# A change to a kernel

A Trainium2 kernel in Tile for eight cores. Each change is traced through the code before it is run; then its result is given, and at the end why.

## The reference

~~~python
import numpy as np
import jax
import jax.numpy as jnp
def _softmax(x, axis=-1):
    return jax.nn.softmax(x, axis=axis)
def _gelu(x):
    return jax.nn.gelu(x, approximate=True)
def _silu(x):
    return jax.nn.silu(x)
def _sigmoid(x):
    return jax.nn.sigmoid(x)
def _layernorm(x, axis=-1, eps=1e-05):
    m = jnp.mean(x, axis=axis, keepdims=True)
    v = jnp.var(x, axis=axis, keepdims=True)
    return (x - m) / jnp.sqrt(v + eps)
def _scatter_add(tgt, idx, src, axis=0):
    return tgt.at[idx].add(src)
def _segment_sum(src, seg, n):
    return jax.ops.segment_sum(src, seg, n)
kernel_name = 'mk_seq_postln_d1_jaxref_r8_ab09dc'
def setup_float32(seed: int=0):
    np.random.seed(seed)
    _w = jnp.asarray
    def _L0_attn_setup():
        import jax, jax.numpy as jnp
        import numpy as np
        EPS = 1e-06
        H = 16
        def rmsnorm(x, w):
            return x * jax.lax.rsqrt(jnp.mean(x * x, axis=-1, keepdims=True) + EPS) * w
        def l2norm(x):
            return x * jax.lax.rsqrt(jnp.sum(x * x, axis=-1, keepdims=True) + EPS)
        def delta_rule(q, k, v, beta):
            B, S, Hh, dk = q.shape
            dv = v.shape[-1]
            qt = jnp.moveaxis(q, 1, 0)
            kt = jnp.moveaxis(k, 1, 0)
            vt = jnp.moveaxis(v, 1, 0)
            bt = jnp.moveaxis(beta, 1, 0)
            def step(Sm, inp):
                qi, ki, vi, bi = inp
                Sk = jnp.einsum('bhkv,bhk->bhv', Sm, ki)
                upd = ki[..., :, None] * (vi - Sk)[..., None, :]
                Sm = Sm + bi[..., None, None] * upd
                oi = jnp.einsum('bhkv,bhk->bhv', Sm, qi)
                return (Sm, oi)
            S0 = jnp.zeros((B, Hh, dk, dv), q.dtype)
            _, out = jax.lax.scan(step, S0, (qt, kt, vt, bt))
            return jnp.moveaxis(out, 0, 1)
        key = jax.random.key(0)
        ks = jax.random.split(key, 12)
        B, S, D, F = (2, 256, 128, 512)
        std = 0.02
        inp = {'hidden_states': jax.random.normal(ks[0], (B, S, D), jnp.float32), 'Wq': jax.random.normal(ks[1], (D, D), jnp.float32) * std, 'Wk': jax.random.normal(ks[2], (D, D), jnp.float32) * std, 'Wv': jax.random.normal(ks[3], (D, D), jnp.float32) * std, 'Wb': jax.random.normal(ks[4], (D, H), jnp.float32) * std, 'Wo': jax.random.normal(ks[5], (D, D), jnp.float32) * std, 'ln1': jnp.ones((D,), jnp.float32), 'ln2': jnp.ones((D,), jnp.float32), 'Wg': jax.random.normal(ks[6], (D, F), jnp.float32) * std, 'Wu': jax.random.normal(ks[7], (D, F), jnp.float32) * std, 'Wd': jax.random.normal(ks[8], (F, D), jnp.float32) * std}
        return inp
    _L0_attn_in = _L0_attn_setup()
    def _L0_ffn_setup():
        import jax, jax.numpy as jnp
        import numpy as np
        FP8_MAX = 448.0
        key = jax.random.key(0)
        k_x, k_w, k_b = jax.random.split(key, 3)
        B, S, IN, OUT = (4, 1024, 128, 128)
        x = jax.random.normal(k_x, (B, S, IN), dtype=jnp.float32)
        w_fp32 = jax.random.normal(k_w, (OUT, IN), dtype=jnp.float32)
        weight_fp8 = w_fp32.astype(jnp.float8_e4m3fn).astype(jnp.float32)
        bias = jax.random.normal(k_b, (OUT,), dtype=jnp.float32)
        input_scale = jnp.ones((1,), dtype=jnp.float32)
        weight_scale = jnp.ones((1,), dtype=jnp.float32)
        return {'x': x, 'weight_fp8': weight_fp8, 'bias': bias, 'input_scale': input_scale, 'weight_scale': weight_scale}
    _L0_ffn_in = _L0_ffn_setup()
    _d = {'L0_attn_hidden_states': _L0_attn_in['hidden_states'], 'L0_attn_Wq': _L0_attn_in['Wq'], 'L0_attn_Wk': _L0_attn_in['Wk'], 'L0_attn_Wv': _L0_attn_in['Wv'], 'L0_attn_Wb': _L0_attn_in['Wb'], 'L0_attn_Wo': _L0_attn_in['Wo'], 'L0_attn_ln1': _L0_attn_in['ln1'], 'L0_attn_ln2': _L0_attn_in['ln2'], 'L0_attn_Wg': _L0_attn_in['Wg'], 'L0_attn_Wu': _L0_attn_in['Wu'], 'L0_attn_Wd': _L0_attn_in['Wd'], 'L0_ffn_weight_fp8': _L0_ffn_in['weight_fp8'], 'L0_ffn_bias': _L0_ffn_in['bias'], 'L0_ffn_input_scale': _L0_ffn_in['input_scale'], 'L0_ffn_weight_scale': _L0_ffn_in['weight_scale']}
    _x0 = _d['L0_attn_hidden_states']
    _d['L0_attn_hidden_states'] = jax.random.normal(jax.random.fold_in(jax.random.key(0), 1), (16, 512, 128), dtype=_x0.dtype)
    del _x0
    return _d
def reference_float32(L0_attn_hidden_states, L0_attn_Wq, L0_attn_Wk, L0_attn_Wv, L0_attn_Wb, L0_attn_Wo, L0_attn_ln1, L0_attn_ln2, L0_attn_Wg, L0_attn_Wu, L0_attn_Wd, L0_ffn_weight_fp8, L0_ffn_bias, L0_ffn_input_scale, L0_ffn_weight_scale):
    def _L0_attn_ref(hidden_states, Wq, Wk, Wv, Wb, Wo, ln1, ln2, Wg, Wu, Wd):
        import jax, jax.numpy as jnp
        import numpy as np
        EPS = 1e-06
        H = 16
        def rmsnorm(x, w):
            return x * jax.lax.rsqrt(jnp.mean(x * x, axis=-1, keepdims=True) + EPS) * w
        def l2norm(x):
            return x * jax.lax.rsqrt(jnp.sum(x * x, axis=-1, keepdims=True) + EPS)
        def delta_rule(q, k, v, beta):
            B, S, Hh, dk = q.shape
            dv = v.shape[-1]
            qt = jnp.moveaxis(q, 1, 0)
            kt = jnp.moveaxis(k, 1, 0)
            vt = jnp.moveaxis(v, 1, 0)
            bt = jnp.moveaxis(beta, 1, 0)
            def step(Sm, inp):
                qi, ki, vi, bi = inp
                Sk = jnp.einsum('bhkv,bhk->bhv', Sm, ki)
                upd = ki[..., :, None] * (vi - Sk)[..., None, :]
                Sm = Sm + bi[..., None, None] * upd
                oi = jnp.einsum('bhkv,bhk->bhv', Sm, qi)
                return (Sm, oi)
            S0 = jnp.zeros((B, Hh, dk, dv), q.dtype)
            _, out = jax.lax.scan(step, S0, (qt, kt, vt, bt))
            return jnp.moveaxis(out, 0, 1)
        B, S, D = hidden_states.shape
        dk = D // H
        x = rmsnorm(hidden_states, ln1)
        q = l2norm(jax.nn.silu(x @ Wq).reshape(B, S, H, dk))
        k = l2norm(jax.nn.silu(x @ Wk).reshape(B, S, H, dk))
        v = jax.nn.silu(x @ Wv).reshape(B, S, H, dk)
        beta = jax.nn.sigmoid(x @ Wb)
        o = delta_rule(q, k, v, beta).reshape(B, S, D)
        h = hidden_states + o @ Wo
        y = rmsnorm(h, ln2)
        h = h + jax.nn.silu(y @ Wg) * (y @ Wu) @ Wd
        return h
    def _L0_ffn_ref(x, weight_fp8, bias, input_scale, weight_scale):
        import jax, jax.numpy as jnp
        import numpy as np
        FP8_MAX = 448.0
        x_q = jnp.clip(x / input_scale, -FP8_MAX, FP8_MAX)
        x_dq = x_q.astype(jnp.float8_e4m3fn).astype(x.dtype) * input_scale
        w_dq = weight_fp8 * weight_scale
        out = jnp.einsum('bsi,oi->bso', x_dq, w_dq) + bias
        return out
    x = L0_attn_hidden_states
    x = _layernorm(x + _L0_attn_ref(x, L0_attn_Wq, L0_attn_Wk, L0_attn_Wv, L0_attn_Wb, L0_attn_Wo, L0_attn_ln1, L0_attn_ln2, L0_attn_Wg, L0_attn_Wu, L0_attn_Wd), axis=-1)
    x = _layernorm(x + _L0_ffn_ref(x, L0_ffn_weight_fp8, L0_ffn_bias, L0_ffn_input_scale, L0_ffn_weight_scale), axis=-1)
    return x
_drawn_inputs = setup_float32
def setup_float32(seed=0):
    import zlib
    import numpy as np
    out = dict(_drawn_inputs(seed))
    spreads = {'L0_attn_ln1': (1.0, 0.6), 'L0_attn_ln2': (1.0, 0.6)}
    factors = {'L0_attn_Wq': 3.12,
     'L0_attn_Wk': 3.108,
     'L0_attn_Wv': 3.086,
     'L0_attn_Wb': 8.0,
     'L0_attn_Wo': 3.096,
     'L0_attn_Wg': 3.544,
     'L0_attn_Wu': 3.528,
     'L0_attn_Wd': 3.534}
    for name, (base, spread) in spreads.items():
        noise = np.random.default_rng([zlib.crc32(name.encode()), seed]).standard_normal(out[name].shape)
        drawn = base * np.exp(spread * noise) if base else spread * noise
        out[name] = jnp.asarray(drawn.astype(out[name].dtype))
    for name, factor in factors.items():
        out[name] = (out[name] * factor).astype(out[name].dtype)
    return out
def setup_inputs():
    return {k: jnp.asarray(v).astype(jnp.bfloat16) for k, v in setup_float32(0).items()}
def reference(**inputs):
    out = reference_float32(**{k: v.astype(jnp.float32) for k, v in inputs.items()})
    return jax.tree.map(lambda v: v.astype(jnp.bfloat16), out)
~~~

## The kernel

This version passes the check below. Lines that stand in the diff are not repeated here, as marked.

~~~python
import ml_dtypes
import numpy as np
from concourse import mybir
import concourse.bass as bass
OP = mybir.AluOpType
AF = mybir.ActivationFunctionType
AX = mybir.AxisListType
PE, ACT, DVE, POOL = (getattr(mybir.EngineType, n) for n in ("PE", "Activation", "DVE", "Pool"))
BF = mybir.dt.bfloat16
FH = mybir.dt.float16
F32 = mybir.dt.float32
# ... lines 12 to 18 stand in the diff
PN = 120 * C
QN = 144 * C
def input_shard_spec():
    return {"L0_attn_hidden_states": (("core_a", "core_b", "hbm"), None, None)}
def _consts():
    p = np.arange(128)
    eye = np.eye(128, dtype=np.float32)
    blk = (p[:, None] // 8 == p[None, :] // 8).astype(np.float32)
    i4 = (p[:, None] % 32 == np.arange(32)[None, :]).astype(np.float32)
    sm = ((p[:, None] // 8) % 4 == np.arange(32)[None, :] // 8).astype(np.float32)
    pm = (p[:, None] // 32 == np.arange(128)[None, :] // 32).astype(np.float32)
    cm = (p[:, None] % 8 == np.arange(8)[None, :]).astype(np.float32)
    ck = np.repeat(cm, 128, axis=1)
    qm = (p[:, None] // 32 == np.arange(4)[None, :]).astype(np.float32)
    first = np.concatenate([eye, blk, i4, sm, pm, -eye], 1)
    return first.astype(ml_dtypes.bfloat16), ck.astype(ml_dtypes.bfloat16), np.concatenate([cm, qm], 1)
def kernel(tc, ins, outs):
    nc = tc.nc
    ve, sc, pe, gp, sy = nc.vector, nc.scalar, nc.tensor, nc.gpsimd, nc.sync
    i = {k.replace("L0_", ""): v for k, v in ins.items()}
    cmat, cmask, cvec = _consts()
    cmat_d, cmask_d, cvec_d = (nc.inline_tensor(a, name=n) for a, n in ((cmat, "cmat"), (cmask, "cmask"), (cvec, "cvec")))
    with tc.sbuf_pool(name="sb", bufs=1) as sb, tc.sbuf_pool(name="wk", bufs=2) as wk, \
            tc.psum_pool(name="mm", bufs=4) as pmm, tc.psum_pool(name="big", bufs=1) as pbig:
        def tl(name, shape, dt=FH, tag=None):
            return sb.tile(shape, dt, name=name, tag=tag or name)
        def mm(dt=F32):
            return pmm.tile([128, 512], dt, name="mm", tag="mm")
# ... lines 47 to 54 stand in the diff
        gp.dma_start(out=CB[:], in_=cmat_d[:, :])
        def load(name, shape, src, eng, dt=BF):
            t = tl(name, shape, dt)
            eng.dma_start(out=t[:], in_=src)
            return t
        wk_ = load("wk_", [128, 128], i["attn_Wk"][:, :], sy)
        ln1 = load("ln1", [128, 1], i["attn_ln1"][:].unsqueeze(1), gp)
        wq = load("wq", [128, 128], i["attn_Wq"][:, :], sy)
        wb = load("wb", [128, 16], i["attn_Wb"][:, :], gp)
        wv = load("wv", [128, 128], i["attn_Wv"][:, :], sy)
        CV = load("CV", [128, 12], cvec_d[:, :], sy, F32)
        CK = load("CK", [128, 1024], cmask_d[:, :], sy)
        ln2 = load("ln2", [128, 1], i["attn_ln2"][:].unsqueeze(1), sy)
        wo = load("wo", [128, 128], i["attn_Wo"][:, :], sy)
        wg = load("wg", [128, 512], i["attn_Wg"][:, :], sy)
        wu = load("wu", [128, 512], i["attn_Wu"][:, :], sy)
        wd = load("wd", [128, 4, 128], i["attn_Wd"].rearrange("(j p) d -> p j d", p=128), sy)
        w8 = load("w8", [128, 128], i["ffn_weight_fp8"][:, :], sy)
        bias = load("bias", [128, 128], i["ffn_bias"][:].unsqueeze(0).to_broadcast([128, 128]), sy)
        isc = load("isc", [128, 1], i["ffn_input_scale"][:].unsqueeze(0).to_broadcast([128, 1]), sy)
        wsc = load("wsc", [128, 1], i["ffn_weight_scale"][:].unsqueeze(0).to_broadcast([128, 1]), sy)
        def const(name, v, n=1):
            t = tl(name, [128, n], F32)
            ve.memset(t[:], v)
            return t
        eps6, half, warm = const("eps6", 1e-6), const("half", -0.5, 4), const("warm", 0.0)
        sc.activation(warm[:], eps6[:], AF.Sqrt)
        hot = tl("hot", [128, 512], BF)
        ve.memset(hot[:], 0.0)
        spin = mm()
        for _ in range(10):
            pe.matmul(spin[:], lhsT=hot[:, :128], rhs=hot[:], start=True, stop=True)
        l1f, l2f, isf, iinv, osc = (tl(n, [128, 1], F32) for n in ("l1f", "l2f", "isf", "iinv", "osc"))
        CH = tl("CH", [128, 576])
        ve.tensor_copy(CH[:], CB[:])
        CKH = tl("CKH", [128, 8, 128])
        idh, oneh, i4h, smh = CH[:, 0:128], CH[:, 128:256], CH[:, 256:288], CH[:, 288:320]
        padm, nidh = CH[:, 320:448].rearrange("p (g k) -> p g k", g=4), CH[:, 448:576]
        idb, oneb = CB[:, 0:128], CB[:, 128:256]
        ve.tensor_copy(l1f[:], ln1[:])
        wbx = tl("wbx", [128, 16, 8], BF)
        w8T = tl("w8T", [128, 128], BF)
        def late_params():
            gp.tensor_copy(CKH[:].rearrange("p c d -> p (c d)"), CK[:])
            ve.tensor_copy(l2f[:], ln2[:])
            ve.tensor_copy(isf[:], isc[:])
            ve.reciprocal(iinv[:], isf[:])
            ve.tensor_tensor(osc[:], isf[:], wsc[:], OP.mult)
            pw = mm(BF)
            pe.transpose(pw[:, 0:128], w8[:], idb)
            sc.copy(w8T[:], pw[:, 0:128])
        def rsqrt(out, v, eps, scale, n, name):
            u = tl(name, [128, n], F32)
# ... lines 108 to 324 stand in the diff
            sc.copy(U[:], ou[:, 0])
            yield
# ... lines 327 to 333 stand in the diff
                if k % 2:
# ... lines 335 to 341 stand in the diff
            for j in range(2):
                pe.matmul(ph[:, 128 * j:128 * j + 128], lhsT=oT[:, j], rhs=wo[:], start=(j == 0), stop=True, skip_group_check=True)
            h = j2(buf("h"))
            ve.tensor_tensor(h, j2(ph[:, :256]), xs, OP.add)
            ss, r2 = tl(f"ssh{b}{hh}", [128, 2], F32), tl(f"r2{b}{hh}", [128, 2], F32)
            for j in range(2):
                sqx = wk.tile([128, 128], BF, name="sqx")
                sc.activation(sqx[:], h[:, j, :], AF.Square, accum_out=ss[:, j:j + 1])
            yield
            rsqrt(r2[:], ss[:], 1e-6, 1.0 / 128, 2, f"r2u{b}{hh}")
            hx = j2(buf("hx"))
            gp.tensor_tensor(hx, h, xs, OP.add)
            yield
            y = j2(buf("y"))
            pt = mm(FH)
            for j in range(2):
                sc.activation(y[:, j, :], h[:, j, :], AF.Copy, scale=r2[:, j:j + 1])
                pe.transpose(pt[:, 128 * j:128 * j + 128], y[:, j, :], idh)
            yT = buf("yT")
            sc.activation(yT, pt[:, :256], AF.Copy, scale=l2f[:])
            yield
            a = buf("a").rearrange("p (f t) -> p f t", f=4)
            for f in range(4):
                pg = mm()
                pe.matmul(pg[:, :256], lhsT=wg[:, 128 * f:128 * f + 128], rhs=yT, start=True, stop=True)
                pe.matmul(pg[:, 256:], lhsT=wu[:, 128 * f:128 * f + 128], rhs=yT, start=False, stop=True, skip_group_check=True)
                sg = wk.tile([128, 256], F32, name="sg", tag=f"sg{b}")
                sc.activation(sg[:], pg[:, :256], AF.Silu)
                ve.tensor_tensor(a[:, f, :], pg[:, 256:], sg[:], OP.mult)
                yield
            pd = mm()
            for j in range(2):
                for f in range(4):
                    pe.matmul(pd[:, 128 * j:128 * j + 128], lhsT=a[:, f, 128 * j:128 * j + 128], rhs=wd[:, f, :],
                              start=(j == 0 and f == 0), stop=True, skip_group_check=True)
            z = j2(buf("z"))
            ve.tensor_tensor(z, j2(pd[:, :256]), hx, OP.add)
            yield
            def moments(z, name, inv=None):
                st, mv, rs, nm = (tl(f"{name}{q}{b}{hh}", [128, 2] + n, F32) for q, n in (("st", [6]), ("mv", [2]), ("rs", []), ("nm", [])))
                for j in range(2):
                    ve.bn_stats(st[:, j, :], z[:, j, :])
                for j in range(2):
                    ve.bn_aggr(mv[:, j, :], st[:, j, :])
                rsqrt(rs[:], mv[:, :, 1], 1e-5, 1.0, 2, f"{name}u{b}{hh}")
                if inv is not None:
                    ve.tensor_scalar(rs[:], rs[:], inv, None, OP.mult)
                ve.scalar_tensor_tensor(nm[:], mv[:, :, 0], -1.0, rs[:], OP.mult, OP.mult)
                return rs, nm
            rs, nm = moments(z, "l1", iinv[:])
            yield
            x1 = j2(buf("x1"))
            for j in range(2):
                sc.activation(x1[:, j, :], z[:, j, :], AF.Identity, scale=rs[:, j:j + 1], bias=nm[:, j:j + 1])
            xc, ex, xq = buf("xc"), buf("ex"), buf("xq")
            ve.tensor_scalar(xc, buf("x1"), 448.0, -448.0, OP.min, OP.max)
            ve.tensor_scalar(ex.bitcast(I32), xc.bitcast(I32), 0x7F800000, None, OP.bitwise_and)
            ve.tensor_scalar(ex, ex, 2.0 ** -6, 1.5 * 2.0 ** 20, OP.max, OP.mult)
            ve.tensor_tensor(xc, xc, ex, OP.add)
            ve.tensor_tensor(xq, xc, ex, OP.subtract)
            xb1 = j2(buf("xb1"))
            gp.tensor_scalar(xb1, x1, isf[:], 0.0, OP.mult, OP.add)
            gp.tensor_tensor(xb1, xb1, bias[:].unsqueeze(1).to_broadcast([128, 2, 128]), OP.add)
            yield
            pt = mm(FH)
            for j in range(2):
                pe.transpose(pt[:, 128 * j:128 * j + 128], xq[:, 128 * j:128 * j + 128], idh)
            xqT = buf("xqT")
            sc.copy(xqT, pt[:, :256])
            po = mm()
            for j in range(2):
                pe.matmul(po[:, 128 * j:128 * j + 128], lhsT=xqT[:, 128 * j:128 * j + 128], rhs=w8T[:],
                          start=(j == 0), stop=True, skip_group_check=True)
            z2 = j2(buf("z2"))
            ve.scalar_tensor_tensor(z2, j2(po[:, :256]), osc[:], xb1, OP.mult, OP.add)
            yield
            rs, nm = moments(z2, "l2")
            yield
            for j in range(2):
# ... lines 421 to 427 stand in the diff
                cc.wait_inc(recv, 16, acquire=[ev[:]])
            for b in range(NB):
                (sy if b else sc).dma_start(out=ov[hh, b], in_=ev[:, :, 256 * b:256 * b + 256])
        def run(gens):
            gens = list(gens)
            while gens:
# ... lines 434 to 500 stand in the diff
        gather(1)
~~~

## The check

Each version is built for the chip and then run in the instruction-level simulator with its race detector on. The run must end, and the outputs must be finite and agree with the reference within bounds. A version can fail by a data race, a semaphore race, a deadlock, NaN or inf, wrong values, a read of memory that it has not written, or a refusal by the build. The simulator fills memory that was never written with NaN and refuses most reads of bytes that still belong to an earlier tile. Tile gives a tile its slot at its first write; tiles of one tag take their slots in the order in which the code first writes them, while other ready work may be reordered; a deadlock over slots is found when the kernel is built.

## Change 1, to the kernel above

~~~diff
--- before.py
+++ after.py
@@ -12,7 +12,7 @@
 I32 = mybir.dt.int32
 NB = 2
 T = 16
-C = 64
+C = 32
 CB_ = 32
 POFF = [sum((15 - r) * C for r in range(s)) for s in range(16)]
 QOFF = [sum(2 * (16 - 2 * r) * C for r in range(s)) for s in range(9)]
@@ -47,8 +47,8 @@
         def bank(k, shape):
             return pbig.tile(shape, F32, name="big", tag=f"big{k}")
         x = tl("x", [128, 2, NB, 2, 128], BF)
-        xv = i["attn_hidden_states"].rearrange("b (h p j) d -> b p h (j d)", h=2, j=2)
-        xo = lambda b: x[:, :, b].rearrange("p h j d -> p h (j d)")
+        xv = i["attn_hidden_states"].rearrange("b (h p j) d -> h p b (j d)", h=2, j=2)
+        xo = lambda h: x[:, h].rearrange("p b j d -> p b (j d)")
         sy.dma_start(out=xo(0), in_=xv[0])
         sc.dma_start(out=xo(1), in_=xv[1])
         CB = tl("CB", [128, cmat.shape[1]], BF)
@@ -108,217 +108,231 @@
             ve.tensor_scalar(u[:], v, scale, eps, OP.mult, OP.add)
             gp.tensor_tensor(out, u[:], half[:, :n], OP.pow)
         fl = lambda a: a.rearrange("p t c -> p (t c)")
-        part = lambda a, b: a.rearrange("p t (h b c) -> p b t h c", h=2, b=NB)[:, b]
-        own = lambda a: a.rearrange("p (t h c) -> p t h c", t=T, h=2)
-        X, K = tl("X", [128, T, 3, C]), tl("K", [128, T, C])
-        vs, nb_ = tl("vs", [128, T, C], tag="s0"), tl("nb", [128, T, C], tag="s1")
-        nk, r2k, rq = tl("nk", [128, T, C], tag="s2"), tl("r2k", [128, T, C], F32, tag="s3"), tl("rq", [128, T, C])
-        V, c_ = tl("V", [128, T, C], tag="s4"), tl("c", [128, T, C], F32)
-        PK, GK = tl("PK", [128, PN], tag="PK"), tl("GK", [128, PN], tag="GK")
-        PQ, GQ = tl("PQ", [128, QN], tag="PQ"), tl("GQ", [128, QN])
-        for k in range(8):
-            o = QOFF[k] + (16 - 2 * k) * C
-            gp.memset(PQ[:, o:o + C], 0.0)
-        ss, r1 = tl("ss", [128, 4, NB], F32), tl("r1", [128, 4, NB], F32)
-        last = {}
-        def squares(b):
+        un = lambda a: a.rearrange("p (t c) -> p t c", t=T)
+        ss, r1 = tl("ss", [128, 2, 4], F32), tl("r1", [128, 2, 4], F32)
+        last, xts = {}, {}
+        def two(name, shape, dt=FH, tag=None):
+            return [tl(f"{name}{hh}", shape, dt, (tag or name) + str(hh)) for hh in range(2)]
+        X, K = two("X", [128, T, 3, C]), two("K", [128, T, C])
+        vs, nb_, nk, rq, V = (two(n, [128, T, C]) for n in ("vs", "nb", "nk", "rq", "V"))
+        r2k, c_ = (two(n, [128, T, C], F32) for n in ("r2k", "c"))
+        PK, GK, PQ, GQ = two("PK", [128, PN]), two("GK", [128, PN]), two("PQ", [128, QN]), two("GQ", [128, QN])
+        kt, km = two("kt", [128, 4, 128]), two("km", [128, 4, 8, 128])
+        wt, ut, um = two("wt", [128, 4, 128]), two("ut", [128, 4, 128]), two("um", [128, 4, 8, 128])
+        S4 = two("S4", [128, C, 32])
+        for hh in range(2):
+            for k in range(8):
+                o = QOFF[k] + (16 - 2 * k) * C
+                gp.memset(PQ[hh][:, o:o + C], 0.0)
+        def squares(hh):
             for j in range(4):
-                xj = x[:, j // 2, b, j % 2, :]
                 sqx = wk.tile([128, 128], BF, name="sqx")
-                sc.activation(sqx[:], xj, AF.Square, accum_out=ss[:, j, b:b + 1])
-            sc.activation(r1[:, :, b], ss[:, :, b], AF.Sqrt, bias=eps6[:], scale=1.0 / 128)
-            ve.reciprocal(r1[:, :, b], r1[:, :, b])
-        def front(b):
-            xh = tl(f"xh{b}", [128, 4, 128])
+                sc.activation(sqx[:], x[:, hh, j // 2, j % 2, :], AF.Square, accum_out=ss[:, hh, j:j + 1])
+            if hh:
+                rsqrt(r1[:, hh], ss[:, hh], 1e-6, 1.0 / 128, 4, "r1u")
+            else:
+                sc.activation(r1[:, hh], ss[:, hh], AF.Sqrt, bias=eps6[:], scale=1.0 / 128)
+                ve.reciprocal(r1[:, hh], r1[:, hh])
+        def front(hh):
+            xh = tl(f"xh{hh}", [128, 4, 128])
             pt = mm(FH)
-            xt = tl(f"xt{b}", [128, T, CB_])
-            for h in range(2):
-                for j in (2 * h, 2 * h + 1):
-                    ve.tensor_scalar(xh[:, j, :], x[:, h, b, j % 2, :], r1[:, j, b:b + 1], None, OP.mult)
+            xt = xts[hh] = tl(f"xt{hh}", [128, T, C])
+            for b in range(NB):
+                for j in (2 * b, 2 * b + 1):
+                    ve.tensor_scalar(xh[:, j, :], x[:, hh, b, j % 2, :], r1[:, hh, j:j + 1], None, OP.mult)
                     pe.transpose(pt[:, 128 * j:128 * j + 128], xh[:, j, :], idh)
-                ve.tensor_scalar(xt[:, :, 16 * h:16 * h + 16].rearrange("p (q j) c -> p j c q", j=2),
-                                 pt[:, 256 * h:256 * h + 256].rearrange("p (j c q) -> p j c q", j=2, q=8),
+                ve.tensor_scalar(xt[:, :, 16 * b:16 * b + 16].rearrange("p (q j) c -> p j c q", j=2),
+                                 pt[:, 256 * b:256 * b + 256].rearrange("p (j c q) -> p j c q", j=2, q=8),
                                  l1f[:], None, OP.mult)
             yield
-            def proj(w, o, f, sc_=1.0):
+            def proj(w, o, f, sc_=1.0, xt=xt):
                 p = mm()
                 pe.matmul(p[:], lhsT=w, rhs=fl(xt[:]), start=True, stop=True)
-                sc.activation(o, own(p[:]), f, scale=sc_)
+                sc.activation(o, un(p[:]), f, scale=sc_)
             def norm(s_):
                 sq = wk.tile([128, 512], BF, name="sq", tag="sq")
-                ve.tensor_tensor(own(sq[:]), s_, s_, OP.mult)
+                ve.tensor_tensor(un(sq[:]), s_, s_, OP.mult)
                 p = mm()
                 pe.matmul(p[:], lhsT=oneb, rhs=sq[:], start=True, stop=True)
-                rt = wk.tile([128, 512], F32, name="rt", tag=f"rt{b}")
+                rt = wk.tile([128, 512], F32, name="rt", tag="rt")
                 sc.activation(rt[:], p[:], AF.Ln, bias=eps6[:])
                 return rt
-            proj(wk_[:], part(K[:], b), AF.Silu)
-            yield
-            proj(wq[:], part(X[:, :, 2, :], b), AF.Silu)
-            yield
-            proj(wv[:], part(vs[:], b), AF.Silu)
-            yield
-            th = tl(f"th{b}", [128, 512])
-            proj(wbx[:].rearrange("p h d -> p (h d)"), own(th[:]), AF.Tanh, 0.5)
-            last[b] = ve.tensor_scalar(part(nb_[:], b), own(th[:]), -0.5, -0.5, OP.mult, OP.add)
-            yield
-            rtk = norm(part(K[:], b))
-            yield
-            rtq = norm(part(X[:, :, 2, :], b))
-            yield
-            sc.activation(part(r2k[:], b), own(rtk[:]), AF.Exp, scale=-1.0)
-            yield
-            sc.activation(part(nk[:], b), own(rtk[:]), AF.Exp, scale=0.5)
-            yield
-            sc.activation(part(rq[:], b), own(rtq[:]), AF.Exp, scale=-0.5)
-            yield
-        def pk_row(r, eng):
+            proj(wk_[:], K[hh][:], AF.Silu)
+            yield
+            proj(wv[:], vs[hh][:], AF.Silu)
+            yield
+            th = tl(f"th{hh}", [128, 512])
+            proj(wbx[:].rearrange("p h d -> p (h d)"), un(th[:]), AF.Tanh, 0.5)
+            last[hh] = ve.tensor_scalar(nb_[hh][:], un(th[:]), -0.5, -0.5, OP.mult, OP.add)
+            yield
+            if hh:
+                for q in range(2):
+                    proj(wq[:], X[q][:, :, 2, :], AF.Silu, xt=xts[q])
+                    yield
+            rtk = norm(K[hh][:])
+            yield
+            if hh:
+                rtq = []
+                for q in range(2):
+                    rtq.append(norm(X[q][:, :, 2, :]))
+                    yield
+            sc.activation(r2k[hh][:], un(rtk[:]), AF.Exp, scale=-1.0)
+            yield
+            sc.activation(nk[hh][:], un(rtk[:]), AF.Exp, scale=0.5)
+            yield
+            if hh:
+                for q in range(2):
+                    sc.activation(rq[q][:], un(rtq[q][:]), AF.Exp, scale=-0.5)
+                    yield
+        def pk_row(hh, r, eng):
             m = 15 - r
-            eng.tensor_tensor(PK[:, POFF[r]:POFF[r] + m * C].rearrange("p (t c) -> p t c", c=C), K[:, r + 1:, :],
-                              K[:, r, :].unsqueeze(1).to_broadcast([128, m, C]), OP.mult)
+            eng.tensor_tensor(PK[hh][:, POFF[r]:POFF[r] + m * C].rearrange("p (t c) -> p t c", c=C), K[hh][:, r + 1:, :],
+                              K[hh][:, r, :].unsqueeze(1).to_broadcast([128, m, C]), OP.mult)
         def gram(P, G, k):
+            n = min(512, G.shape[1] - k)
             p = mm()
-            pe.matmul(p[:], lhsT=oneh, rhs=P[:, k:k + 512], start=True, stop=True)
-            sc.copy(G[:, k:k + 512], p[:])
-        def pq_row(r):
+            pe.matmul(p[:, :n], lhsT=oneh, rhs=P[:, k:k + n], start=True, stop=True)
+            sc.copy(G[:, k:k + n], p[:, :n])
+        def pq_row(hh, r):
             m = T - r
             o = QOFF[r // 2] + (r % 2) * (m + 2) * C
-            gp.tensor_tensor(PQ[:, o:o + m * C].rearrange("p (t c) -> p t c", c=C), X[:, r:, 2, :],
-                             K[:, r, :].unsqueeze(1).to_broadcast([128, m, C]), OP.mult)
-        def by_tokens(o, src, j0, n):
+            gp.tensor_tensor(PQ[hh][:, o:o + m * C].rearrange("p (t c) -> p t c", c=C), X[hh][:, r:, 2, :],
+                             K[hh][:, r, :].unsqueeze(1).to_broadcast([128, m, C]), OP.mult)
+        def by_tokens(o, src):
             kj = wk.tile([128, 4, T, 8], FH, name="kj")
-            ve.tensor_copy(kj[:, :n], src[:, :, 8 * j0:8 * (j0 + n)].rearrange("p t (j c) -> p j t c", c=8))
+            ve.tensor_copy(kj[:], src.rearrange("p t (j c) -> p j t c", c=8))
             pt = mm(FH)
-            for j in range(n):
+            for j in range(4):
                 pe.transpose(pt[:, 128 * j:128 * j + 128], kj[:, j].rearrange("p t c -> p (t c)"), idh)
-            sc.copy(o[:, j0:j0 + n].rearrange("p j d -> p (j d)"), pt[:, :128 * n])
-        kt, km = tl("kt", [128, 8, 128]), tl("km", [128, 8, 8, 128])
-        fill = [(c, 0) for c in range(8)]
-        def mask_kp(j):
-            gp.tensor_tensor(km[:, j], kt[:, j, :].unsqueeze(1).to_broadcast([128, 8, 128]), CKH[:], OP.mult)
-        def mask_k(c, h):
-            ve.tensor_scalar(km[:, 4 * h:4 * h + 4, c, :], kt[:, 4 * h:4 * h + 4], CV[:, c:c + 1], None, OP.mult)
-        acc = []
-        def init():
+            sc.copy(o[:].rearrange("p j d -> p (j d)"), pt[:, :512])
+        def mask_kp(hh, j):
+            gp.tensor_tensor(km[hh][:, j], kt[hh][:, j, :].unsqueeze(1).to_broadcast([128, 8, 128]), CKH[:], OP.mult)
+        def mask_k(hh, c):
+            ve.tensor_scalar(km[hh][:, :, c, :], kt[hh][:], CV[:, c:c + 1], None, OP.mult)
+        acc = {}
+        def init(hh):
             for k in range(2):
                 ts = slice(8 * k, 8 * k + 8)
-                ve.tensor_tensor(V[:, ts], vs[:, ts], nk[:, ts], OP.mult)
-                ve.tensor_tensor(c_[:, ts], nb_[:, ts], r2k[:, ts], OP.mult)
-            for q in range(4):
-                a = bank(q, [128, 4, 2, C])
-                acc.append(a)
-                tq = lambda t: t.rearrange("p (i q) c -> p q i c", q=4)[:, q]
-                pe.matmul(a[:, :, 0, :], lhsT=nidh, rhs=tq(V[:]), start=True, stop=True)
-                pe.matmul(a[:, :, 1, :], lhsT=idh, rhs=tq(K[:]), start=False, stop=True, skip_group_check=True)
-        def solve():
-            gk, gq = 2 * 512, 0
+                ve.tensor_tensor(V[hh][:, ts], vs[hh][:, ts], nk[hh][:, ts], OP.mult)
+                ve.tensor_tensor(c_[hh][:, ts], nb_[hh][:, ts], r2k[hh][:, ts], OP.mult)
+            for q in range(2):
+                a = bank(2 * hh + q, [128, 8, 2, C])
+                acc[hh, q] = a
+                tq = lambda t: t.rearrange("p (i q) c -> p q i c", q=2)[:, q]
+                pe.matmul(a[:, :, 0, :], lhsT=nidh, rhs=tq(V[hh][:]), start=True, stop=True)
+                pe.matmul(a[:, :, 1, :], lhsT=idh, rhs=tq(K[hh][:]), start=False, stop=True, skip_group_check=True)
+        def solve(hh):
+            Xh, G = X[hh], GK[hh]
             later = []
             for r in range(T):
                 n = 15 - r
-                ve.tensor_tensor(X[:, r, 0:2, :], acc[r % 4][:, r // 4],
-                                 c_[:, r, :].unsqueeze(1).to_broadcast([128, 2, C]), OP.mult)
+                ve.tensor_tensor(Xh[:, r, 0:2, :], acc[hh, r % 2][:, r // 2],
+                                 c_[hh][:, r, :].unsqueeze(1).to_broadcast([128, 2, C]), OP.mult)
                 for f in later:
                     f()
                 later = []
                 if r == T - 1:
                     break
-                g = GK[:, POFF[r]:POFF[r] + n * C].rearrange("p (t c) -> p t c", c=C)
-                tm = tl(f"tm{r}_", [128, n, 2, C], tag=f"tm{r % 2}_")
+                g = G[:, POFF[r]:POFF[r] + n * C].rearrange("p (t c) -> p t c", c=C)
+                tm = tl(f"tm{r}_{hh}", [128, n, 2, C], tag=f"tm{r % 2}_{hh}")
                 def prod(lo, hi):
                     ve.tensor_tensor(tm[:, lo:hi], g[:, lo:hi].unsqueeze(2).to_broadcast([128, hi - lo, 2, C]),
-                                     X[:, r, 0:2, :].unsqueeze(1).to_broadcast([128, hi - lo, 2, C]), OP.mult)
+                                     Xh[:, r, 0:2, :].unsqueeze(1).to_broadcast([128, hi - lo, 2, C]), OP.mult)
                 def add(t0, k, tm=tm, r=r):
-                    pe.matmul(acc[t0 % 4][:, t0 // 4:t0 // 4 + k], lhsT=idh,
-                              rhs=tm[:, t0 - r - 1:t0 - r + 4 * (k - 1)] if k == 1 else tm[:, bass.DynSlice(t0 - r - 1, k, step=4)],
+                    pe.matmul(acc[hh, t0 % 2][:, t0 // 2:t0 // 2 + k], lhsT=idh,
+                              rhs=tm[:, t0 - r - 1:t0 - r] if k == 1 else tm[:, bass.DynSlice(t0 - r - 1, k, step=2)],
                               start=False, stop=True, skip_group_check=True)
-                prod(0, 1)
-                add(r + 1, 1)
+                if n <= 2:
+                    prod(0, n)
+                    add(r + 1, 1)
+                else:
+                    prod(0, 1)
+                    add(r + 1, 1)
+                    prod(1, n)
                 if n > 1:
-                    prod(1, n)
-                    for t0 in (r + 2, r + 3, r + 4):
-                        if t0 < T:
-                            add(t0, (T - 1 - t0) // 4 + 1)
-                    if r + 5 < T:
-                        later.append(lambda t0=r + 5, add=add: add(t0, (T - 1 - t0) // 4 + 1))
-                for _ in range(2):
-                    if gk < PN:
-                        gram(PK, GK, gk)
-                        gk += 512
-                    elif gq < QN:
-                        gram(PQ, GQ, gq)
-                        gq += 512
-                if r >= 3 and fill:
-                    mask_k(*fill.pop(0))
-            while gq < QN:
-                gram(PQ, GQ, gq)
-                gq += 512
-        wt, ut, um = tl("wt", [128, 8, 128]), tl("ut", [128, 8, 128]), tl("um", [128, 8, 8, 128])
-        S4 = tl("S4", [128, C, 32])
-        ap, sf = tl("ap", [128, C, 4, 32], tag="PK"), tl("sf", [128, C, 4, 32], tag="GK")
-        sp = []
-        def mask_u(j, eng):
-            eng.tensor_tensor(um[:, j], ut[:, j, :].unsqueeze(1).to_broadcast([128, 8, 128]), CKH[:], OP.mult)
-        def block(j, split=False):
+                    add(r + 2, (T - 1 - r) // 2)
+                if n > 2:
+                    later.append(lambda t0=r + 3, add=add: add(t0, (T - 1 - t0) // 2 + 1))
+                yield
+        ap, sf = [], []
+        sp = {}
+        def mask_u(hh, j, eng):
+            eng.tensor_tensor(um[hh][:, j], ut[hh][:, j, :].unsqueeze(1).to_broadcast([128, 8, 128]), CKH[:], OP.mult)
+        def block(hh, j, split=False):
             p = mm()
             for g in range(4):
                 o, gs = p[32 * g:32 * g + 32, :256], slice(32 * g, 32 * g + 32)
-                pe.matmul(o, lhsT=wt[:, j, gs], rhs=km[:, j, :, gs], start=True, stop=True,
+                pe.matmul(o, lhsT=wt[hh][:, j, gs], rhs=km[hh][:, j, :, gs], start=True, stop=True,
                           tile_position=(0, 32 * g), skip_group_check=True)
                 pe.matmul(o, lhsT=CH[:, gs], rhs=i4h.unsqueeze(1).to_broadcast([128, 8, 32]), start=False, stop=True,
                           tile_position=(0, 32 * g), skip_group_check=True)
             for g in range(4):
                 gs = slice(32 * g, 32 * g + 32)
-                pe.matmul(sp[j // 2][gs, 8 * (j % 2):8 * (j % 2) + 8, :], lhsT=kt[:, j, gs], rhs=um[:, j, :, gs],
+                pe.matmul(sp[hh, j // 2][gs, 8 * (j % 2):8 * (j % 2) + 8, :], lhsT=kt[hh][:, j, gs], rhs=um[hh][:, j, :, gs],
                           start=(j % 2 == 0), stop=True, tile_position=(0, 32 * g), skip_group_check=True)
             for g in range(4):
-                o, i_ = ap[:, 8 * j:8 * j + 8, g, :], p[:, :256].rearrange("p (c k) -> p c k", k=32)
+                o, i_ = ap[hh][:, 8 * j:8 * j + 8, g, :], p[:, :256].rearrange("p (c k) -> p c k", k=32)
                 if split and g > 1:
                     ve.tensor_scalar(o, i_, CV[:, 8 + g:9 + g], None, OP.mult)
                 else:
                     sc.activation(o, i_, AF.Copy, scale=CV[:, 8 + g:9 + g])
-        at = lambda b, c: 32 * (c // 16) + 16 * b + c % 16
+        def trans(hh):
+            ap.append(tl(f"ap{hh}", [128, C, 4, 32], tag=f"PK{hh}"))
+            sf.append(tl(f"sf{hh}", [128, C, 4, 32], tag=f"GK{hh}"))
+            by_tokens(wt[hh], X[hh][:, :, 1, :])
+            by_tokens(ut[hh], X[hh][:, :, 0, :])
+            for b in range(NB):
+                sp[hh, b] = bank(2 * hh + b, [128, 16, 32])
+            for j in (0, 2):
+                mask_u(hh, j, ve)
+                block(hh, j, True)
+            for j in (1, 3):
+                mask_u(hh, j, ve)
         def pad(b, c, eng):
-            k = at(b, c)
-            eng.tensor_tensor(sf[:, k:k + 4], S4[:, k:k + 4, :].unsqueeze(2).to_broadcast([128, 4, 4, 32]),
+            hh, k = c // 16, 16 * b + c % 16
+            eng.tensor_tensor(sf[hh][:, k:k + 4], S4[hh][:, k:k + 4, :].unsqueeze(2).to_broadcast([128, 4, 4, 32]),
                               padm.unsqueeze(1).to_broadcast([128, 4, 4, 32]), OP.mult)
-        def chain(b):
-            for c in range(CB_ - 1):
-                k, k1, q = at(b, c), at(b, c + 1), sp[2 * (c // 16) + b]
+        def chain(b, hh):
+            q = sp[hh, b]
+            for c in range(16):
+                k = 16 * b + c
+                if hh and c == 15:
+                    break
+                S1 = S4[hh][:, k + 1, :] if c < 15 else S4[1][:, 16 * b, :]
                 with tc.high_priority():
-                    if c:
-                        pe.matmul(q[:, c % 16, :], lhsT=ap[:, k].rearrange("p g k -> p (g k)"), rhs=S4[:, k, :],
+                    if c or hh:
+                        pe.matmul(q[:, c, :], lhsT=ap[hh][:, k].rearrange("p g k -> p (g k)"), rhs=S4[hh][:, k, :],
                                   start=False, stop=True, skip_group_check=True)
-                    ve.tensor_tensor(S4[:, k1, :], q[:, c % 16, :], smh, OP.mult)
+                    ve.tensor_tensor(S1, q[:, c, :], smh, OP.mult)
                 if c % 4 == 3:
-                    pad(b, c - 3, ve)
+                    pad(b, 16 * hh + c - 3, ve)
                 yield
         ov = outs[0].rearrange("(r b) (h p j) d -> h b p r (j d)", b=NB, h=2, j=2)
         mine = [tl(f"mine{hh}", [128, NB, 256], BF) for hh in range(2)]
         F32S = ("h", "hx", "z", "x1", "xc", "ex", "xb1", "z2")
         FHS = ("oT", "y", "yT", "xq", "xqT", "a")
-        OLD = dict(h="s0", hx="s2", z="s4", x1="s1", a="s3")
         bufs = {}
         def tail_bufs(hh):
-            if hh:
-                w, v = tl("w32", [128, 4096], F32, "um"), tl("w16", [128, 8192], FH, "km")
+            w = [tl(f"w{q}{hh}", [128, 2048], F32, f"{q}m{hh}") for q in "ku"]
+            v = tl(f"w16{hh}", [128, 4608], FH, f"PQ{hh}" if hh else "w16")
             for n, k in enumerate(F32S):
-                bufs[k, hh] = w[:, 512 * n:512 * n + 512] if hh else tl(k, [128, 512], F32, OLD.get(k))[:]
+                bufs[k, hh] = w[n // 4][:, 512 * (n % 4):512 * (n % 4) + 512]
             for n, k in enumerate(FHS):
                 m = 2048 if k == "a" else 512
-                bufs[k, hh] = v[:, 512 * n:512 * n + m] if hh else tl(k, [128, m], FH, OLD.get(k))[:]
+                bufs[k, hh] = v[:, 512 * n:512 * n + m]
         def tail(b, hh):
-            k0 = 32 * hh + 16 * b
+            k0 = 16 * b
             cs = slice(k0, k0 + 16)
             buf = lambda k: bufs[k, hh].rearrange("p (b f) -> p b f", b=NB)[:, b]
             j2 = lambda a: a.rearrange("p (j d) -> p j d", j=2)
             if hh:
                 pad(b, 28, ve)
             ou = bank(2 * hh + b, [128, 2, T, 16])
-            pe.matmul(ou[:, 0], lhsT=idh, rhs=X[:, :, 0, cs], start=True, stop=True)
+            pe.matmul(ou[:, 0], lhsT=idh, rhs=X[hh][:, :, 0, cs], start=True, stop=True)
             for c in range(16):
                 k = k0 + c
-                pe.matmul(ou[:, :, :, c].rearrange("p k t -> p t k"), lhsT=sf[:, k].rearrange("p g k -> p (g k)"),
-                          rhs=X[:, :, 1:3, k], start=False, stop=True, skip_group_check=True)
+                pe.matmul(ou[:, :, :, c].rearrange("p k t -> p t k"), lhsT=sf[hh][:, k].rearrange("p g k -> p (g k)"),
+                          rhs=X[hh][:, :, 1:3, k], start=False, stop=True, skip_group_check=True)
                 if c % 8 == 7:
                     yield
             U = wk.tile([128, T, 16], FH, name="U", tag=f"U{b}")
@@ -327,7 +341,7 @@
             for k in range(8):
                 m = T - 2 * k
                 pr = wk.tile([128, 2, m, 16], FH, name="pr", tag=f"pr{b}")
-                g = GQ[:, QOFF[k]:QOFF[k + 1]].rearrange("p (e t c) -> p e t c", e=2, c=C)
+                g = GQ[hh][:, QOFF[k]:QOFF[k + 1]].rearrange("p (e t c) -> p e t c", e=2, c=C)
                 ve.tensor_tensor(pr[:], g[:, :, :, cs], U[:, 2 * k:2 * k + 2, :].unsqueeze(2).to_broadcast([128, 2, m, 16]), OP.mult)
                 for e in range(2):
                     pe.matmul(ou[:, 1, 2 * k + e:], lhsT=idh, rhs=pr[:, e, e:], start=False, stop=True, skip_group_check=True)
@@ -335,7 +349,7 @@
                     yield
             oT = j2(buf("oT"))
             tj = lambda a: a.rearrange("p (q j) c -> p j c q", j=2)
-            ve.tensor_tensor(oT.rearrange("p j (c q) -> p j c q", q=8), tj(ou[:, 1]), tj(rq[:, :, cs]), OP.mult)
+            ve.tensor_tensor(oT.rearrange("p j (c q) -> p j c q", q=8), tj(ou[:, 1]), tj(rq[hh][:, :, cs]), OP.mult)
             yield
             xs = x[:, hh, b]
             ph = mm()
@@ -421,7 +435,7 @@
                 sc.activation(mine[hh][:, b, 128 * j:128 * j + 128], z2[:, j, :], AF.Identity, scale=rs[:, j:j + 1], bias=nm[:, j:j + 1])
             yield
         def gather(hh):
-            ev = tl(f"ev{hh}", [128, 8, 512], BF, tag=("PQ", "GQ")[hh])
+            ev = tl(f"ev{hh}", [128, 8, 512], BF, tag=("PQ0", "GQ0")[hh])
             with tc.collective(replica_groups=[list(range(8))], shared_outs=[ev[:]], sems=1) as cc:
                 (recv,) = cc.sems
                 cc.remote_dma_broadcast_einops(ev[:], mine[hh][:].rearrange("p b f -> p (b f)"), remote_sem=recv, repeat="R p f -> S p R f")
@@ -434,67 +448,117 @@
                 for g in list(gens):
                     if next(g, gens) is gens:
                         gens.remove(g)
-        for b in range(NB):
-            squares(b)
+        def grams(hh, q=False):
+            P, G = (PQ[hh], GQ[hh]) if q else (PK[hh], GK[hh])
+            for k in range(0, G.shape[1], 512):
+                gram(P, G, k)
+                yield
+        def seq(*gens):
+            for g in gens:
+                yield from g
+        def calls(fs):
+            for f in fs:
+                f()
+                yield
+        def step(g):
+            return next(g, gens_end) is not gens_end
+        gens_end = object()
+        squares(0)
         gp.tensor_copy(wbx[:], wb[:].unsqueeze(2).to_broadcast([128, 16, 8]))
-        run(front(b) for b in range(NB))
+        f0 = front(0)
+        for _ in range(2):
+            next(f0)
         for r in range(10, 15):
-            pk_row(r, gp)
-        for r in range(T):
-            pq_row(r)
-        for r in (0, 1):
-            pk_row(r, ve)
-        for k in range(2):
-            gram(PK, GK, 512 * k)
-        by_tokens(kt, K, 0, 4)
-        by_tokens(kt, K, 4, 4)
-        for r in range(2, 10):
-            pk_row(r, ve)
-        init()
+            pk_row(0, r, gp)
         for _ in range(3):
-            mask_k(*fill.pop(0))
-        with tc.issue_after(last[1].ins):
+            next(f0)
+        for r in (0, 1, 2):
+            pk_row(0, r, ve)
+        g0 = grams(0)
+        next(g0)
+        run([f0])
+        next(g0)
+        init(0)
+        for r in range(3, 10):
+            pk_row(0, r, ve)
+        squares(1)
+        with tc.issue_after(last[0].ins):
             late_params()
-        for j in range(4, 8):
-            mask_kp(j)
-        solve()
-        chains = [chain(b) for b in range(NB)]
-        with tc.manual_schedule(engines={PE}):
-            ve.memset(S4[:, 0, :], 0.0)
-            ve.memset(S4[:, 16, :], 0.0)
-            by_tokens(ut, X[:, :, 0, :], 0, 4)
-            by_tokens(wt, X[:, :, 1, :], 0, 4)
-            mask_u(0, ve)
-            mask_u(2, ve)
-            by_tokens(ut, X[:, :, 0, :], 4, 4)
-            by_tokens(wt, X[:, :, 1, :], 4, 4)
-            for j in range(4, 8):
-                mask_u(j, gp)
-            sp += [bank(k, [128, 16, 32]) for k in range(4)]
-            block(0, True)
-            block(2, True)
-            mask_u(1, ve)
-            mask_u(3, ve)
-            for c in range(17):
-                for g in chains:
-                    next(g)
-                if c in (1, 3, 7, 9, 13, 14):
-                    block({1: 1, 3: 3, 7: 4, 9: 6, 13: 5, 14: 7}[c])
+        def half1():
+            f1 = front(1)
+            for k in range(3):
+                next(f1)
+                yield
+            for r in range(10, 15):
+                pk_row(1, r, gp)
+            for k in range(3):
+                next(f1)
+                yield
+            for r in range(16):
+                pq_row(0, r)
+            for r in range(0, 10, 2):
+                pk_row(1, r, ve)
+                pk_row(1, r + 1, ve)
+                step(f1)
+                yield
+            while step(f1):
+                yield
+            by_tokens(kt[1], K[1][:])
+            for j in range(4):
+                mask_kp(1, j)
+            for r in range(16):
+                pq_row(1, r)
+            init(1)
+            yield
+        h1 = half1()
+        s0 = solve(0)
+        fill = calls([lambda: by_tokens(kt[0], K[0][:])] + [lambda c=c: mask_k(0, c) for c in range(8)])
+        n = 0
+        while step(s0):
+            step(g0)
+            step(h1)
+            n += 1
+            if n > 3:
+                step(fill)
+        run([fill, h1])
+        for hh in range(2):
+            ve.memset(S4[0][:, 16 * hh, :], 0.0)
+        trans(0)
+        s1, g1 = solve(1), seq(grams(1), grams(0, True))
+        step(g1)
+        step(g1)
+        c0 = [chain(b, 0) for b in range(NB)]
+        n = 0
+        while step(s1):
+            step(g1)
+            step(g1)
+            for g in c0:
+                step(g)
+            if n in (1, 3):
+                block(0, {1: 1, 3: 3}[n])
+            n += 1
+        run(c0 + [g1])
+        trans(1)
         tail_bufs(0)
         back = [tail(b, 0) for b in range(NB)]
-        for c in range(17, CB_ - 1):
-            for g in chains:
-                next(g)
+        c1 = [chain(b, 1) for b in range(NB)]
+        g1 = grams(1, True)
+        for n in range(16):
+            for g in c1:
+                step(g)
+            if n in (1, 3):
+                block(1, {1: 1, 3: 3}[n])
             for g in back:
-                next(g)
+                step(g)
+            step(g1)
         tail_bufs(1)
         front2 = [tail(b, 1) for b in range(NB)]
         while front2 or back:
             for g in list(front2):
-                if next(g, back) is back:
+                if not step(g):
                     front2.remove(g)
             for g in list(back):
-                if next(g, front2) is front2:
+                if not step(g):
                     back.remove(g)
                     if not back:
                         gather(0)
~~~

### Trace

1. Hunks in order.
- `C` goes 64 to 32, so `PN` = 3840 and `QN` = 4608.
- `xv`/`xo` load by half instead of by batch.
- Every per-chunk tile becomes a pair, with tags such as `X0`, `X1`. `front`, `init`, `solve`, `block` and `chain` take `hh`. `acc` and `sp` use banks `big{2hh+q}`. `rt` now has one tag. `tail_bufs` uses tags `km`, `um`, `PQ1` and `w16`.
- `tail` indexes `sf[hh]`, `X[hh]`, `GQ[hh]` and `rq[hh]`.
- `gather` puts `ev` on `PQ0`/`GQ0`.
- The driver is rewritten with generators, and `manual_schedule` goes.

2. Input layout. A core holds 2 batches of 512 tokens. `"b (h p j) d -> h p b (j d)"` with h=2, j=2 gives p=128, and `xv[h]` is [128, 2, 256], which matches `x[:, h]` as "p b (j d)". `squares` reads `x[:, hh, j // 2, j % 2, :]`, so j//2 is the batch, and `front` pairs it with `r1[:, hh, j:j+1]`, j = 2b+jj. Token 2p+j with p = 8c+q lands at t = 2q+j, chunk 16b+c. These agree.

3. Is `xt` right for the late q projections? `front(1)` calls `proj(wq[:], X[q][:, :, 2, :], AF.Silu, xt=xts[q])`, and both `xts` entries exist by then. In `half1` six `next(f1)` run before `pq_row(0, r)`: xt, K, vs, nb, X[0], X[1]. Both query columns are therefore written before `pq_row` reads them. `pk_row(1, ...)` follows the third `next`, after K.

4. Do the `rt` slots deadlock? The tag has 2 buffers. `rtk` of half 0 takes slot A and is read by `r2k` and `nk`. In `front(1)`, `rtk` takes B, the first `rtq` takes A, and the second needs B while the reads of `rtk` stand later in the code. Three tiles would be live in code order. The first write of the second `rtq` is a Ln that waits for `sc.activation(r2k[hh][:], ...)` and the `nk` Exp. Those two need only `rtk` and write tiles of their own, so they are ready work that the build may place first. They need no `mm` slot and no later `rt` tile. There is no cycle, since no manual schedule fixes the order here.

5. GK before use. `gram` count is ceil(3840/512) = 8, the last with n = 256. The first gram reads PK 0..511, rows 0 and 1; the second reads up to 1023, into row 2 (928..1343). Rows 0, 1, 2 are written first. Row 0 of `solve(0)` needs 480 elements, row 1 needs 928; then row 2 needs 1344 with four grams (2048) done, and row 4 needs 2080 with six (3072). Half 1 advances two grams per row, after two at the start. `g1` is 8 + 9 = 17 steps and is drained before `run(c0 + [g1])`.

6. Solver indices. `acc[hh, t%2]` is [8,2,32] fp32, 2048 bytes, exactly a bank. At r=0: `add(1,1)`, `add(2,7)` covers 2..14, and the deferred `add(3,7)` covers 3..15 from tm indices 2..14, inside n=15. At r=12, n=3: 13, 14, deferred 15. At r=13: `prod(0,2)`, `add(14,1)`, `add(15,1)`. At r=14: `add(15,1)`. The deferred add for token r+3 runs after the read for r+1 and before that of r+3. `later` survives the `yield`, being local to the generator. Each tm tile is fully read before tile r+2 of its tag is written.

7. Starts in shared banks. `init` starts with V, clearing the bank, and the K columns with start=False overwrite. In `sp[hh, j//2]`, even j starts and odd j writes columns 8..15 where bits are clear. The Trainium skill's PSUM page says `first_mm` clears the whole bank in the quadrants written and that bits clear means overwrite. Could the scheduler swap block 0 and block 1, now that the PE schedule is not manual? They share a tile and a bank, and same-bank TensorE pairs keep queue order, so the start stays ahead.

8. State chain. `S4[0][:, 0]` and `[:, 16]` are zeroed. Half 0 at c=0 skips the matmul and reads `q[:, 0]`; c=15 writes `S4[1][:, 16b]` and pads 12..15. Half 1 does a matmul at c=0 from that state, c=14 writes column 16b+15, and c=15 breaks. The missing pad is `pad(b, 28, ve)`, giving hh=1, k=16b+12. Blocks 1 and 3 are issued at n=1 and 3, long before c=8. Sixteen steps finish `chain(b, 1)`.

9. Tag reuse. `ap0`/`sf0` follow PK0's eight grams and GK0's solver reads. `ap1`/`sf1` follow `run(c0 + [g1])`. `w` is 8192 bytes on km/um of 8192; `w16` needs 2560+2048 = 4608 elements, and PQ1 holds 4608. Its nine grams finish inside the 16-trip loop, before `tail_bufs(1)`. km0/um0 are last read by block 3 of half 0. `ev` at 8192 bytes fits PQ0 and GQ0 at 9216; GQ0's readers, the half-0 tails, are done before `gather(0)`.

10. Space. One half: X 3072, K 1024, five at 1024, r2k/c 4096, PK/GK 16384, PQ/GQ 18432, kt/km 9216, wt/ut/um 10240, S4 2048, xh/xt/th 3072, tm 3712, giving 76416; twice, 152832. Weights, constants and x come to about 14700, w16 and mine 11264, wk about 18944, small vectors about 2400. The sum is near 200100 against about 212,800, leaving over 12 KiB. PSUM is 4 + 4 banks.

11. Remaining operands. `rsqrt` for `squares(1)` uses `half[:, :4]`, which is four wide. GpSimd touches only SBUF in `pk_row`, `pq_row` and `mask_kp`. PQ pad columns at QOFF + (16-2k)C are memset for both halves, and odd rows start one column after. `last[0]` is set by `front(0)` before `issue_after`. `fill` needs nine steps and is drained before `run([fill, h1])`.

12. Weighing: no place leads to a fault. The riskiest access is the third `rt` tile against two slots; it closes because the `r2k` and `nk` Exps of `rtk` are ready without it. The next is the half-to-half state, closed by `S4[1][:, 16 * b, :]` written at c=15. The forecast is that the version passes.

Verdict before the run: it passes the check (chance of passing: 84 in 100).

### Result

The version passed the check.

## Why change 1 passed

A near version gave wrong values:

~~~text
AssertionError: relative error 2.626900e-01 > 2e-2
assert 0.2626899715485713 < 0.02
~~~

From that version to this one:

~~~diff
--- before.py
+++ after.py
@@ -111,5 +111,5 @@
         un = lambda a: a.rearrange("p (t c) -> p t c", t=T)
         ss, r1 = tl("ss", [128, 2, 4], F32), tl("r1", [128, 2, 4], F32)
-        last = {}
+        last, xts = {}, {}
         def two(name, shape, dt=FH, tag=None):
             return [tl(f"{name}{hh}", shape, dt, (tag or name) + str(hh)) for hh in range(2)]
@@ -137,5 +137,5 @@
             xh = tl(f"xh{hh}", [128, 4, 128])
             pt = mm(FH)
-            xt = tl(f"xt{hh}", [128, T, C])
+            xt = xts[hh] = tl(f"xt{hh}", [128, T, C])
             for b in range(NB):
                 for j in (2 * b, 2 * b + 1):
@@ -146,5 +146,5 @@
                                  l1f[:], None, OP.mult)
             yield
-            def proj(w, o, f, sc_=1.0):
+            def proj(w, o, f, sc_=1.0, xt=xt):
                 p = mm()
                 pe.matmul(p[:], lhsT=w, rhs=fl(xt[:]), start=True, stop=True)
@@ -168,5 +168,5 @@
             if hh:
                 for q in range(2):
-                    proj(wq[:], X[q][:, :, 2, :], AF.Silu)
+                    proj(wq[:], X[q][:, :, 2, :], AF.Silu, xt=xts[q])
                     yield
             rtk = norm(K[hh][:])
~~~

The place most easily broken is the query projection of half 0. `front(0)` no longer projects queries; `front(1)` does it for both halves in `for q in range(2)`, after its own `xt` exists. The inner `proj` would by default take the `xt` of the generator it is defined in, which is half 1's. The call `proj(wq[:], X[q][:, :, 2, :], AF.Silu, xt=xts[q])` together with `xt = xts[hh] = tl(f"xt{hh}", [128, T, C])` sends `xt0` to `X0` and `xt1` to `X1`.

The near version lacks exactly this: its call has no `xt` argument, so both trips read `fl(xt[:])` of half 1. `X[0][:, :, 2, :]` then holds half 1's queries. `PQ[0]`, the output products of half 0 and `rq[0]` (normed from the same wrong columns) all follow. Every byte is written and ordered, so the values stay finite and no race arises; only the comparison sees it: `relative error 2.626900e-01 > 2e-2`. Keys, values and betas of half 0 stay right, because their calls run inside `front(0)`.

The rule comes from the code: which tile the closure's `xt` names. `xts[0]` is filled before use, since `run([f0])` finishes `front(0)` before `half1` starts.

On a chip. No chip run of this version is shown, and a pass in the simulator leaves that open.

The trace in hindsight. The forecast was right. Step 3 reached the deciding place: it asked which `xt` the late query projections read and closed it with `xt=xts[q]`; the near run confirms that this argument matters. Step 12 did not name it among the riskiest places.

Step 5 holds in "reads up to 1023, into row 2 (928..1343)": `POFF[2]` is (15 + 14) * 32 = 928, and row 2 has 13 * 32 = 416 elements, so it ends at 1343. Its "g1 is 8 + 9 = 17 steps" also holds, as does step 9's 4608.

Step 4 rested on a guess about how the build reorders the Exps; the pass settles that no slot deadlock is found. Step 10 used rounded sums for the weights, constants and small vectors; the build's acceptance settles the space.

To carry over. When a change moves a projection out of the generator for its own half into another half's, check which input tile the helper's closure binds for each trip, not only where the output goes.
